# Ordering of the ScalarE and VectorE reads of the shared MI bank around the layer-0 expert boost

A Trainium2 kernel in raw Bass, reviewed for correctness before it was run.

## The reference

~~~python
import numpy as np
import jax
import jax.numpy as jnp
def _softmax(x, axis=-1):
    return jax.nn.softmax(x, axis=axis)
def _gelu(x):
    return jax.nn.gelu(x, approximate=True)
def _silu(x):
    return jax.nn.silu(x)
def _sigmoid(x):
    return jax.nn.sigmoid(x)
def _layernorm(x, axis=-1, eps=1e-05):
    m = jnp.mean(x, axis=axis, keepdims=True)
    v = jnp.var(x, axis=axis, keepdims=True)
    return (x - m) / jnp.sqrt(v + eps)
def _scatter_add(tgt, idx, src, axis=0):
    return tgt.at[idx].add(src)
def _segment_sum(src, seg, n):
    return jax.ops.segment_sum(src, seg, n)
kernel_name = 'mk_seq_postln_d2_jaxref_r8_4e1522'
def setup_inputs(seed: int=0):
    np.random.seed(seed)
    _w = jnp.asarray
    def _L0_attn_setup():
        import jax, jax.numpy as jnp
        import numpy as np
        D_MODEL = 128
        NUM_HEADS = 16
        D_HEAD = D_MODEL // NUM_HEADS
        key = jax.random.key(seed)
        ks = jax.random.split(key, 5)
        B, T = (4, 256)
        x = jax.random.normal(ks[0], (B, T, D_MODEL), dtype=jnp.float32)
        s = 1.0 / np.sqrt(D_MODEL)
        W_qkv = jax.random.uniform(ks[1], (3 * D_MODEL, D_MODEL), jnp.float32, -s, s)
        b_qkv = jax.random.uniform(ks[2], (3 * D_MODEL,), jnp.float32, -s, s)
        W_out = jax.random.uniform(ks[3], (D_MODEL, D_MODEL), jnp.float32, -s, s)
        b_out = jax.random.uniform(ks[4], (D_MODEL,), jnp.float32, -s, s)
        return {'x': x, 'W_qkv': W_qkv, 'b_qkv': b_qkv, 'W_out': W_out, 'b_out': b_out}
    _L0_attn_in = _L0_attn_setup()
    def _L0_ffn_setup():
        import jax, jax.numpy as jnp
        import numpy as np
        D = 128
        E = 8
        H = 256
        TOP_K = 2
        ALPHA = 0.5
        LN_EPS = 1e-05
        def _experts_all(x, W1, b1, W2, b2):
            h = jax.nn.relu(jnp.einsum('bld,edh->eblh', x, W1) + b1[:, None, None, :])
            return jnp.einsum('eblh,ehd->ebld', h, W2) + b2[:, None, None, :]
        def _selected_expert(x, expert_idx, W1, b1, W2, b2):
            oh = jax.nn.one_hot(expert_idx, E, dtype=x.dtype)
            return jnp.einsum('ebld,ble->bld', _experts_all(x, W1, b1, W2, b2), oh)
        def _layer_norm(x, gamma, beta):
            mu = jnp.mean(x, axis=-1, keepdims=True)
            var = jnp.mean(jnp.square(x - mu), axis=-1, keepdims=True)
            return (x - mu) * jax.lax.rsqrt(var + LN_EPS) * gamma + beta
        key = jax.random.key(seed)
        ks = jax.random.split(key, 8)
        x = jax.random.normal(ks[0], (2, 256, D), dtype=jnp.float32)
        gate_W = jax.random.normal(ks[1], (D, E), dtype=jnp.float32) * 0.02
        gate_b = jnp.zeros((E,), dtype=jnp.float32)
        W1 = jax.random.normal(ks[2], (E, D, H), dtype=jnp.float32) * 0.02
        b1 = jnp.zeros((E, H), dtype=jnp.float32)
        W2 = jax.random.normal(ks[3], (E, H, D), dtype=jnp.float32) * 0.02
        b2 = jnp.zeros((E, D), dtype=jnp.float32)
        ln_gamma = jnp.ones((D,), dtype=jnp.float32)
        ln_beta = jnp.zeros((D,), dtype=jnp.float32)
        return {'x': x, 'gate_W': gate_W, 'gate_b': gate_b, 'W1': W1, 'b1': b1, 'W2': W2, 'b2': b2, 'ln_gamma': ln_gamma, 'ln_beta': ln_beta}
    _L0_ffn_in = _L0_ffn_setup()
    def _L1_attn_setup():
        import jax, jax.numpy as jnp
        import numpy as np
        DIM = 128
        HEADS = 16
        HEAD_DIM = DIM // HEADS
        def feature_map(x):
            return jnp.where(x > 0, x + 1.0, jnp.exp(x))
        key = jax.random.key(seed)
        ks = jax.random.split(key, 11)
        B, N, D = (4, 1024, DIM)
        s = 1.0 / np.sqrt(D)
        inp = {'x': jax.random.normal(ks[0], (B, N, D), dtype=jnp.float32), 'wg_w': jax.random.normal(ks[1], (D, D), dtype=jnp.float32) * s, 'wg_b': jnp.zeros((D,), dtype=jnp.float32), 'wq_w': jax.random.normal(ks[2], (D, D), dtype=jnp.float32) * s, 'wq_b': jnp.zeros((D,), dtype=jnp.float32), 'wk_w': jax.random.normal(ks[3], (D, D), dtype=jnp.float32) * s, 'wk_b': jnp.zeros((D,), dtype=jnp.float32), 'wv_w': jax.random.normal(ks[4], (D, D), dtype=jnp.float32) * s, 'wv_b': jnp.zeros((D,), dtype=jnp.float32), 'out_w': jax.random.normal(ks[5], (D, D), dtype=jnp.float32) * s, 'out_b': jnp.zeros((D,), dtype=jnp.float32)}
        return inp
    _L1_attn_in = _L1_attn_setup()
    def _L1_ffn_setup():
        import jax, jax.numpy as jnp
        import numpy as np
        E, K, D = (8, 2, 128)
        B, S = (2, 512)
        def _layernorm(x, g, b, eps=1e-06):
            m = jnp.mean(x, axis=-1, keepdims=True)
            v = jnp.var(x, axis=-1, keepdims=True)
            return (x - m) * jax.lax.rsqrt(v + eps) * g + b
        key = jax.random.key(seed)
        ks = jax.random.split(key, 6)
        n = lambda k, shape, scale: jax.random.normal(k, shape, jnp.float32) * scale
        return {'x': n(ks[0], (B, S, D), 1.0), 'gate_w': n(ks[1], (D, E), 0.02), 'w1': n(ks[2], (E, D, 2 * D), 0.02), 'b1': jnp.zeros((E, 2 * D), jnp.float32), 'w2': n(ks[3], (E, 2 * D, D), 0.02), 'b2': jnp.zeros((E, D), jnp.float32), 'ln_g': jnp.ones((E, D), jnp.float32), 'ln_b': jnp.zeros((E, D), jnp.float32)}
    _L1_ffn_in = _L1_ffn_setup()
    _d = {'L0_attn_x': _L0_attn_in['x'], 'L0_attn_W_qkv': _L0_attn_in['W_qkv'], 'L0_attn_b_qkv': _L0_attn_in['b_qkv'], 'L0_attn_W_out': _L0_attn_in['W_out'], 'L0_attn_b_out': _L0_attn_in['b_out'], 'L0_ffn_gate_W': _L0_ffn_in['gate_W'], 'L0_ffn_gate_b': _L0_ffn_in['gate_b'], 'L0_ffn_W1': _L0_ffn_in['W1'], 'L0_ffn_b1': _L0_ffn_in['b1'], 'L0_ffn_W2': _L0_ffn_in['W2'], 'L0_ffn_b2': _L0_ffn_in['b2'], 'L0_ffn_ln_gamma': _L0_ffn_in['ln_gamma'], 'L0_ffn_ln_beta': _L0_ffn_in['ln_beta'], 'L1_attn_wg_w': _L1_attn_in['wg_w'], 'L1_attn_wg_b': _L1_attn_in['wg_b'], 'L1_attn_wq_w': _L1_attn_in['wq_w'], 'L1_attn_wq_b': _L1_attn_in['wq_b'], 'L1_attn_wk_w': _L1_attn_in['wk_w'], 'L1_attn_wk_b': _L1_attn_in['wk_b'], 'L1_attn_wv_w': _L1_attn_in['wv_w'], 'L1_attn_wv_b': _L1_attn_in['wv_b'], 'L1_attn_out_w': _L1_attn_in['out_w'], 'L1_attn_out_b': _L1_attn_in['out_b'], 'L1_ffn_gate_w': _L1_ffn_in['gate_w'], 'L1_ffn_w1': _L1_ffn_in['w1'], 'L1_ffn_b1': _L1_ffn_in['b1'], 'L1_ffn_w2': _L1_ffn_in['w2'], 'L1_ffn_b2': _L1_ffn_in['b2'], 'L1_ffn_ln_g': _L1_ffn_in['ln_g'], 'L1_ffn_ln_b': _L1_ffn_in['ln_b']}
    _x0 = _d['L0_attn_x']
    _d['L0_attn_x'] = jax.random.normal(jax.random.fold_in(jax.random.key(seed), 1), (8, 256, 128), dtype=_x0.dtype)
    del _x0
    return _d
def reference(L0_attn_x, L0_attn_W_qkv, L0_attn_b_qkv, L0_attn_W_out, L0_attn_b_out, L0_ffn_gate_W, L0_ffn_gate_b, L0_ffn_W1, L0_ffn_b1, L0_ffn_W2, L0_ffn_b2, L0_ffn_ln_gamma, L0_ffn_ln_beta, L1_attn_wg_w, L1_attn_wg_b, L1_attn_wq_w, L1_attn_wq_b, L1_attn_wk_w, L1_attn_wk_b, L1_attn_wv_w, L1_attn_wv_b, L1_attn_out_w, L1_attn_out_b, L1_ffn_gate_w, L1_ffn_w1, L1_ffn_b1, L1_ffn_w2, L1_ffn_b2, L1_ffn_ln_g, L1_ffn_ln_b):
    def _L0_attn_ref(x, W_qkv, b_qkv, W_out, b_out):
        import jax, jax.numpy as jnp
        import numpy as np
        D_MODEL = 128
        NUM_HEADS = 16
        D_HEAD = D_MODEL // NUM_HEADS
        B, T, C = x.shape
        H, Dh = (NUM_HEADS, D_HEAD)
        scale = jnp.sqrt(jnp.asarray(Dh, dtype=x.dtype))
        qkv = x @ W_qkv.T + b_qkv
        qkv = qkv.reshape(B, T, 3, H, Dh)
        q = qkv[:, :, 0].transpose(0, 2, 1, 3)
        k = qkv[:, :, 1].transpose(0, 2, 1, 3)
        v = qkv[:, :, 2].transpose(0, 2, 1, 3)
        attn = jnp.einsum('bhqd,bhkd->bhqk', q, k) / scale
        attn = jax.nn.softmax(attn, axis=-1)
        out = jnp.einsum('bhqk,bhkd->bhqd', attn, v)
        out = out.transpose(0, 2, 1, 3).reshape(B, T, C)
        return out @ W_out.T + b_out
    def _L0_ffn_ref(x, gate_W, gate_b, W1, b1, W2, b2, ln_gamma, ln_beta):
        import jax, jax.numpy as jnp
        import numpy as np
        D = 128
        E = 8
        H = 256
        TOP_K = 2
        ALPHA = 0.5
        LN_EPS = 1e-05
        def _experts_all(x, W1, b1, W2, b2):
            h = jax.nn.relu(jnp.einsum('bld,edh->eblh', x, W1) + b1[:, None, None, :])
            return jnp.einsum('eblh,ehd->ebld', h, W2) + b2[:, None, None, :]
        def _selected_expert(x, expert_idx, W1, b1, W2, b2):
            oh = jax.nn.one_hot(expert_idx, E, dtype=x.dtype)
            return jnp.einsum('ebld,ble->bld', _experts_all(x, W1, b1, W2, b2), oh)
        def _layer_norm(x, gamma, beta):
            mu = jnp.mean(x, axis=-1, keepdims=True)
            var = jnp.mean(jnp.square(x - mu), axis=-1, keepdims=True)
            return (x - mu) * jax.lax.rsqrt(var + LN_EPS) * gamma + beta
        residual = x
        gate_logits = jnp.einsum('bld,de->ble', x, gate_W) + gate_b
        gate_weights = jax.nn.softmax(gate_logits, axis=-1)
        topk_vals, topk_idx = jax.lax.top_k(gate_weights, TOP_K)
        boost = jax.lax.stop_gradient(x)
        outs = []
        for i in range(TOP_K):
            eo = _selected_expert(boost, topk_idx[:, :, i], W1, b1, W2, b2)
            outs.append(eo)
            if i < TOP_K - 1:
                boost = boost + ALPHA * jax.lax.stop_gradient(eo)
        fused = sum((topk_vals[:, :, i:i + 1] * outs[i] for i in range(TOP_K)))
        return _layer_norm(residual + fused, ln_gamma, ln_beta)
    def _L1_attn_ref(x, wg_w, wg_b, wq_w, wq_b, wk_w, wk_b, wv_w, wv_b, out_w, out_b):
        import jax, jax.numpy as jnp
        import numpy as np
        DIM = 128
        HEADS = 16
        HEAD_DIM = DIM // HEADS
        def feature_map(x):
            return jnp.where(x > 0, x + 1.0, jnp.exp(x))
        B, N, D = x.shape
        H, Hd = (HEADS, HEAD_DIM)
        q = (x @ wq_w + wq_b).reshape(B, N, H, Hd)
        k = (x @ wk_w + wk_b).reshape(B, N, H, Hd)
        v = (x @ wv_w + wv_b).reshape(B, N, H, Hd)
        gate = jax.nn.sigmoid(x @ wg_w + wg_b)
        q = feature_map(q)
        k = feature_map(k)
        kv = jnp.einsum('bnhd,bnhe->bhde', k, v)
        z = 1.0 / (jnp.einsum('bnhd,bhd->bnh', q, k.sum(axis=1)) + 1e-06)
        scores = jnp.einsum('bnhd,bhde,bnh->bnhe', q, kv, z)
        out = scores.reshape(B, N, D)
        return gate * out @ out_w + out_b
    def _L1_ffn_ref(x, gate_w, w1, b1, w2, b2, ln_g, ln_b):
        import jax, jax.numpy as jnp
        import numpy as np
        E, K, D = (8, 2, 128)
        B, S = (2, 512)
        def _layernorm(x, g, b, eps=1e-06):
            m = jnp.mean(x, axis=-1, keepdims=True)
            v = jnp.var(x, axis=-1, keepdims=True)
            return (x - m) * jax.lax.rsqrt(v + eps) * g + b
        orig_shape = x.shape
        xt = x.reshape(-1, orig_shape[-1])
        scores = xt @ gate_w
        ew, ei = jax.lax.top_k(scores, K)
        ew = jax.nn.softmax(ew, axis=-1)
        mask = ei[None, :, :] == jnp.arange(E)[:, None, None]
        wE = jnp.sum(ew[None, :, :] * mask, axis=-1)
        h = jax.nn.gelu(jnp.einsum('td,edf->etf', xt, w1) + b1[:, None, :], approximate=False)
        o = jnp.einsum('etf,efd->etd', h, w2) + b2[:, None, :]
        y = _layernorm(xt[None, :, :] + o, ln_g[:, None, :], ln_b[:, None, :])
        out = jnp.einsum('et,etd->td', wE, y)
        return out.reshape(orig_shape)
    x = L0_attn_x
    x = _layernorm(x + _L0_attn_ref(x, L0_attn_W_qkv, L0_attn_b_qkv, L0_attn_W_out, L0_attn_b_out), axis=-1)
    x = _layernorm(x + _L0_ffn_ref(x, L0_ffn_gate_W, L0_ffn_gate_b, L0_ffn_W1, L0_ffn_b1, L0_ffn_W2, L0_ffn_b2, L0_ffn_ln_gamma, L0_ffn_ln_beta), axis=-1)
    x = _layernorm(x + _L1_attn_ref(x, L1_attn_wg_w, L1_attn_wg_b, L1_attn_wq_w, L1_attn_wq_b, L1_attn_wk_w, L1_attn_wk_b, L1_attn_wv_w, L1_attn_wv_b, L1_attn_out_w, L1_attn_out_b), axis=-1)
    x = _layernorm(x + _L1_ffn_ref(x, L1_ffn_gate_w, L1_ffn_w1, L1_ffn_b1, L1_ffn_w2, L1_ffn_b2, L1_ffn_ln_g, L1_ffn_ln_b), axis=-1)
    return x
_drawn_inputs = setup_inputs
def setup_inputs(seed=0):
    import zlib
    import numpy as np
    out = dict(_drawn_inputs(seed))
    spreads = {'L0_ffn_gate_b': (0.0, 0.612),
     'L0_ffn_b1': (0.0, 0.8),
     'L0_ffn_b2': (0.0, 0.535),
     'L0_ffn_ln_gamma': (1.0, 0.2),
     'L0_ffn_ln_beta': (0.0, 0.1),
     'L1_attn_wg_b': (0.0, 0.8),
     'L1_attn_wq_b': (0.0, 2.0),
     'L1_attn_wk_b': (0.0, 2.0),
     'L1_attn_wv_b': (0.0, 0.1),
     'L1_attn_out_b': (0.0, 0.1),
     'L1_ffn_b1': (0.0, 0.8),
     'L1_ffn_b2': (0.0, 0.288),
     'L1_ffn_ln_g': (1.0, 0.2),
     'L1_ffn_ln_b': (0.0, 0.1)}
    factors = {'L0_ffn_gate_W': 4.125,
     'L0_ffn_W1': 7.972,
     'L0_ffn_W2': 5.979,
     'L1_attn_wq_w': 4.877,
     'L1_attn_wk_w': 2.931,
     'L1_ffn_w1': 4.173,
     'L1_ffn_w2': 3.824}
    for name, (base, spread) in spreads.items():
        noise = np.random.default_rng([zlib.crc32(name.encode()), seed]).standard_normal(out[name].shape)
        drawn = base * np.exp(spread * noise) if base else spread * noise
        out[name] = jnp.asarray(drawn.astype(out[name].dtype))
    for name, factor in factors.items():
        out[name] = (out[name] * factor).astype(out[name].dtype)
    return out
~~~

## The kernel before

This version failed with a data race:

~~~text
PsumBankConflict: PSUM bank conflict (core 0): DVE READ(MI) and the earlier Activation READ(MI) both use PSUM bank 7, partitions 0-31, and nothing orders them: the earlier instruction is Activation instruction #48 and engine DVE is only synchronized with Activation instructions through #47. Two engines may not access one 2048-byte PSUM bank within the same 32-partition quadrant at the same time, reads included and whether or not their bytes overlap (here partitions 0-127 on Activation and 0-127 on DVE): the bank is one single-ported RAM per partition and the hardware does not arbitrate. On trn2 the NEFF runs to completion and NRT reports TRAINIUM_NC_ERROR_TYPE_PSUM_COLLISION (NRT_EXEC_COMPLETED_WITH_ERR, code 1004), a colliding read can return corrupted data and a colliding Activation or DVE write is mostly dropped; measured for every pairing of a PE write, an Activation read or write and a DVE read or write in one block, clean across quadrants and across banks. Order the two with a semaphore wait, or put them on different banks. (neuron-cc's scheduler fences such pairs, in a pass concourse does not run; Tile serializes the accesses to each PSUM bank.)
Prior Instruction I-754 : ACT Activation wait:S[out0T_psum]>=0 out=[dt.float32@eo_set:[[512, 128], [1, 256]]] in=[dt.float32@MI_set:[[512, 128], [1, 256]], 0, 1, 0] func=ActivationFunctionType.Identity  update:S[out0_copied]++1
[cut]
~~~

Parts that the change does not touch are left out, as marked.

~~~python
from contextlib import ExitStack
import concourse.bass as bass
from concourse import mybir
F32 = mybir.dt.float32
F32R = mybir.dt.float32r
U32 = mybir.dt.uint32
ALU = mybir.AluOpType
ACT = mybir.ActivationFunctionType
AX_X = mybir.AxisListType.X
P = 128
D = 128
HEADS = 16
DH = D // HEADS
EXPERTS = 8
HID = 256
PAIRS = EXPERTS // 2
POOL_LOW1 = (1, 3, 4, 5)
POOLED = 3
HH = HID // P
SEQS = 8
T = 256
TT = T // P
G = 4
QD = 4
PIECES = 4
SCALE = 1.0 / float(DH) ** 0.5
BIG = 1.0e30
INFO = 32
LN_EPS = 1e-5
LN_EPS_EXPERT = 1e-6
NINF = EXPERTS * HID + D
PACK_A = [("wqk", 2 * D), ("bqk", 2), ("wv", D), ("ident", P)]
PACK_B = [("wo", D), ("g0w", EXPERTS), ("iota", EXPERTS), ("blockmask", P), ("wq1", D), ("bq1", 1),
          ("wkvg", 3 * D), ("wout", D), ("g1w", EXPERTS), ("b1b", EXPERTS * HH), ("b2t", EXPERTS), ("lowrows", 1)]
ROW_A = [("bv", D)]
ROW_B = [("bo", D), ("g0b", EXPERTS), ("gam0", D), ("bet0", D), ("bkvg", 3 * D), ("bout", D),
         ("lng", EXPERTS * D)]
def build(nc, xT, xtok, pack_a, pack_b, row_a, row_b, lnb, info, w1a, w2a, w1b, w2b, out):
    with ExitStack() as ctx:
        def sb(name, shape, dt=F32):
            return ctx.enter_context(nc.sbuf_tensor(name, shape, dt))
        def bank(name):
            return ctx.enter_context(nc.psum_tensor(name, [P, 512], F32))
# ... lines 44 to 81 left out
        PRING = 8
# ... lines 83 to 102 left out
        HRING = 4
# ... lines 104 to 122 left out
        KVG = sb("KVG", [P, TT, 3 * D + 2])
        kf = sb("kf", [P, TT, D])
        den1 = sb("den1", [P, TT, HEADS])
        BD = sb("BD", [P, D + HEADS])
# ... lines 127 to 144 left out
        GRING = 2
        gf = sb("gf", [P, GRING, HH * T])
        oT1 = sb("oT1", [P, 2, 2 * T])
        V = sb("V", [P, TT, EXPERTS, D])
# ... lines 149 to 170 left out
        HIGH = [W1H[0][:], W2H[0][:], W1H[1][:], W2H[1][:]]
        LOW = [W1L[0][:], W2L[0][:], W1L[1][:], W2L[1][:]]
# ... lines 173 to 175 left out
        SA = [bank(f"SA{n}") for n in range(2)]
        SB = [bank(f"SB{n}") for n in range(2)]
        PA = bank("PA")
        Z = [bank(f"Z{n}") for n in range(2)]
        MI = bank("MI")
        stacks = nc.dram_tensor("stacks", [2, QD, PIECES, 32, T], F32)
        q_stack, k_stack = stacks[0], stacks[1]
        sem, per_sequence = {}, {}
        for name, per in (
# ... lines 185 to 194 left out
                ("hid0_psum", 2 * EXPERTS), ("hid0_high", 2 * EXPERTS), ("hid0_low", 2 * EXPERTS - POOLED), ("hid0_low_pool", POOLED), ("hid0_relu", POOLED),
                ("out0_psum", 2 * EXPERTS), ("out0_copied", 2), ("boosted", 3), ("out0T_psum", 1),
                ("moe0_norm", 18), ("moe0_power", 2), ("xbet_done", 1), ("x2_done", TT),
                ("x2T_psum", 1), ("x2T_done", 1), ("q1_psum", 1), ("kvg_psum", TT), ("q1_min", 1),
# ... lines 199 to 211 left out
            sem[name] = ctx.enter_context(nc.semaphore(name))
# ... lines 213 to 248 left out
                for r in (0, 2):
                    sp.dma_start(q_stack[:, r], qkH[:, 0].bitcast(F32)).then_inc(sem["stack_out"], 16)
                for r in (0, 1):
                    sp.dma_start(k_stack[:, r], qkH[:, 1].bitcast(F32)).then_inc(sem["stack_out"], 16)
                sp.wait_ge(sem["qk_low"], count("qk_low", b, 2))
                sp.dma_start(q_stack[:, 1], qkL[:, 0].bitcast(F32)).then_inc(sem["stack_out"], 16)
                sp.dma_start(k_stack[:, 2], qkL[:, 1].bitcast(F32)).then_inc(sem["stack_out"], 16)
                sp.wait_ge(sem["stack_out"], count("stack_out", b, 16 * 6))
                sp.wait_ge(sem["exp_psum"], count("exp_psum", b - 1, HEADS))
                sp.dma_start(Qs[:].rearrange("p g t -> p (g t)").bitcast(F32),
                             q_stack.rearrange("i r (d g) t -> (i r d) (g t)", g=G)).then_inc(sem["stack_in"], 16)
                for i in range(QD):
                    sp.dma_start(Km[32 * i:32 * i + 32, i].rearrange("p g t -> p (g t)").bitcast(F32),
                                 k_stack[i].rearrange("r (d g) t -> (r d) (g t)", g=G)).then_inc(sem["stack_in"], 16)
            def store(b):
                sp.wait_ge(sem["res_done"], count("res_done", b, TT))
                sp.dma_start(out[b], res[:]).then_inc(sem["stored"], 16)
            sp.dma_start(packA[:], pack_a).then_inc(sem["near_consts"], 16)
            load_x(0)
            sp.dma_start(rowA[:], row_a[None, :].broadcast_to([P, row_a.shape[0]])).then_inc(sem["near_consts"], 16)
            sp.wait_ge(sem["filled"], 1)
            sp.dma_start(q_stack[:, PIECES - 1].rearrange("i (a b) t -> i a (b t)", a=8),
                         Km[0:32, QD - 1].rearrange("p g t -> p (g t)").bitcast(F32)).then_inc(sem["stack_filled"], 16)
            sp.dma_start(k_stack[:, PIECES - 1].rearrange("i (a b) t -> i a (b t)", a=8),
                         Mx[0:32].rearrange("p g a b -> p (g a b)")).then_inc(sem["stack_filled"], 16)
            sp.wait_ge(sem["stack_filled"], 16 * 2)
            sp.wait_ge(sem["km_cleared"], 1)
            stack(0)
            load_x(1)
            for n, source in enumerate((w2a, w1b)):
                sp.wait_ge(sem["raw_split"], n + 1)
                sp.dma_start(rawW, source).then_inc(sem["raw_in"], 16)
            stack(1)
            sp.wait_ge(sem["raw_split"], 3)
            sp.dma_start(rawW, w2b).then_inc(sem["raw_in"], 16)
            sp.dma_start(Lnb[:], lnb).then_inc(sem["raw_in"], 16)
            load_x(2)
            stack(2)
            load_x(3)
            stack(3)
            with sp.Fori(2, SEQS - 2) as t:
                load_x(t + 2)
                store(t - 2)
                stack(t + 2)
            for b in range(SEQS - 4, SEQS):
                store(b)
            sp.wait_ge(sem["stored"], 16 * SEQS)
        @block.gpsimd
        def _(pool):
            pool.memset(Mx[:].rearrange("p g a b -> p (g a b)"), 1.0).then_inc(sem["cleared"], 1)
            pool.wait_ge(sem["cleared"], 1)
            pool.memset(Km[:, QD - 1].rearrange("p g t -> p (g t)").bitcast(F32), 0.0).then_inc(sem["filled"], 1)
            pool.memset(Km[:, 0:QD - 1].rearrange("p i g t -> p (i g t)").bitcast(F32),
                        0.0).then_inc(sem["km_cleared"], 1)
            pool.memset(Vst[:].rearrange("p a b c -> p (a b c)"), 0.0).then_inc(sem["cleared"], 1)
            pool.memset(route[:].rearrange("p a b c -> p (a b c)"), 0.0).then_inc(sem["cleared"], 1)
            pool.wait_ge(sem["cleared"], 3)
            pool.memset(Vst[:, :, :, DH:DH + 1], 1.0).then_inc(sem["filled"], 1)
            pool.memset(route[:, :, :, 16:18], 1.0).then_inc(sem["filled"], 1)
            pool.memset(mhalf[:], -0.5).then_inc(sem["filled"], 1)
            pool.memset(KVG[:, :, 3 * D:3 * D + 2], 1.0).then_inc(sem["filled"], 1)
            pool.wait_ge(sem["stack_filled"], 16 * 2)
            pool.memset(Mx[:].rearrange("p g a b -> p (g a b)"), 0.0).then_inc(sem["filled"], 1)
            def split_low(k):
                pool.wait_ge(sem["raw_high"], k + 1)
                pool.tensor_tensor(LOW[k], rawW, HIGH[k].bitcast(F32), ALU.subtract).then_inc(sem["raw_split"], 1)
            def gelu_low(b, e):
                pool.wait_ge(sem["hid1_high"], count("hid1_high", b, e + 1))
                pool.tensor_tensor(hL[:, e % HRING], gf[:, e % GRING], hH[:, e % HRING].bitcast(F32),
                                   ALU.subtract).then_inc(sem["hid1_low_pool"], 1)
            def relu_low(b, n):
                k = n // 2
                pool.wait_ge(sem["hid0_high"], count("hid0_high", b, n + 1))
                pool.tensor_tensor(hL[:, n % HRING], gf[:, k % GRING], hH[:, n % HRING].bitcast(F32),
                                   ALU.subtract).then_inc(sem["hid0_low_pool"], 1)
            def power(target, variance, name):
                pool.tensor_tensor(target, variance, mhalf[:, 0:variance.shape[1]], ALU.pow).then_inc(sem[name], 1)
            def lin_power(b):
                pool.wait_ge(sem["lin_norm"], count("lin_norm", b, 6))
                pool.wait_ge(sem["x3_done"], count("x3_done", b - 1, TT))
                power(rsC[:], mvC[:, :, 1], "lin_power")
            def turn(t):
                z, l, m, a = t - 2, t - 1, t, t + 1
                if only(t, -1):
                    split_low(0)
                    pool.wait_ge(sem["consts"], 16 * 2)
                if has(a):
                    pool.wait_ge(sem["x_in"], count("x_in", a, 32))
                    pool.wait_ge(sem["x1_done"], count("x1_done", a - 1, TT))
                    pool.tensor_tensor(xb[:], xto[:], Bo[:, None, :].broadcast_to([P, TT, D]),
                                       ALU.add).then_inc(sem["xb_done"], 1)
                if only(t, -1):
                    split_low(1)
                    split_low(2)
                if has(l):
                    pool.wait_ge(sem["x2_done"], count("x2_done", l, TT))
                    pool.wait_ge(sem["x3_done"], count("x3_done", l - 1, TT))
                    pool.tensor_tensor(xob[:], x2[:], Bout[:, None, :].broadcast_to([P, TT, D]),
                                       ALU.add).then_inc(sem["xob_done"], 1)
                if has(m):
                    relu_low(m, 1)
                    pool.wait_ge(sem["x1_done"], count("x1_done", m, TT))
                    pool.wait_ge(sem["x2_done"], count("x2_done", m - 1, TT))
                    pool.tensor_tensor(xbet[:], x1[:], Bet0[:, None, :].broadcast_to([P, TT, D]),
                                       ALU.add).then_inc(sem["xbet_done"], 1)
                if has(z):
                    pool.wait_ge(sem["expert_norm"], count("expert_norm", z, 21))
                    power(rsD[:], vrD[:], "expert_power")
                if has(m):
                    relu_low(m, 3)
                if has(z):
                    pool.wait_ge(sem["expert_norm"], count("expert_norm", z, 23))
                    pool.sem_inc(sem["held"], 1)
                    for n in range(EXPERTS * only(t, SEQS + 1), TT * EXPERTS):
                        tt, e = divmod(n, EXPERTS)
                        if n == 6 and has(m):
                            relu_low(m, 5)
                        pool.tensor_scalar(V[:, tt, e], V[:, tt, e], aD[:, n:n + 1], cD[:, n:n + 1],
                                           ALU.mult, ALU.add).then_inc(sem["expert_scaled"], 1)
                elif has(m):
                    relu_low(m, 5)
                if only(t, 0):
                    split_low(3)
                if has(z):
                    for tt in range(only(t, SEQS + 1), TT):
                        if tt == 1 and has(l) and not has(m):
                            lin_power(l)
                        scaled = (tt + 1 - only(t, SEQS + 1)) * EXPERTS
                        pool.wait_ge(sem["expert_scaled"], count("expert_scaled", z, scaled))
                        pool.tensor_tensor(V[:, tt], V[:, tt], Lng, ALU.mult).then_inc(sem["expert_gamma"], 1)
                if has(l) and has(m):
                    lin_power(l)
                if has(z):
                    pool.wait_ge(sem["last_norm"], count("last_norm", z, 7))
                    power(rsE[:], mvE[:, :, 1], "last_power")
                if has(m):
                    pool.wait_ge(sem["moe0_norm"], count("moe0_norm", m, 9))
                    pool.wait_ge(sem["moe0_norm"], count("moe0_norm", m - 1, 11))
                    power(rsB[:, 0], mvB[:, 0, :, 1], "moe0_power")
                if has(l):
                    gelu_low(l, 1)
                if has(a):
                    pool.wait_ge(sem["attn_norm"], count("attn_norm", a, 6))
                    pool.wait_ge(sem["x1_done"], count("x1_done", a - 1, TT))
                    power(rsA[:], mvA[:, :, 1], "attn_power")
                if has(m):
                    pool.wait_ge(sem["moe0_norm"], count("moe0_norm", m, 18))
                    pool.wait_ge(sem["x2_done"], count("x2_done", m - 1, TT))
                    power(rsB[:, 1], mvB[:, 1, :, 1], "moe0_power")
                if has(l):
                    for e in POOL_LOW1[1:]:
                        gelu_low(l, e)
            for t in range(-1, 2):
                turn(t)
            with pool.Fori(2, SEQS - 2) as t:
                turn(t)
            for t in range(SEQS - 2, SEQS + 2):
                turn(t)
        @block.scalar
        def _(act):
            def qk_high(b):
                act.wait_ge(sem["qk_psum"], count("qk_psum", b, 1))
                act.wait_ge(sem["stack_out"], count("stack_out", b - 1, 16 * 6))
                for a in range(2):
                    act.activation(qkH[:, a], MI[:, a * T:(a + 1) * T], ACT.Identity,
                                   bias=Bqk[:, a:a + 1]).then_inc(sem["qk_high"], 1)
            def attn_exp(b, h):
                act.wait_ge(sem["exp_psum"], count("exp_psum", b, h + 1))
                if h < PRING:
                    act.wait_ge(sem["pv_psum"], count("pv_psum", b - 1, (HEADS - PRING + h) // QD + 1))
                else:
                    act.wait_ge(sem["pv_psum"], count("pv_psum", b, (h - PRING) // QD + 1))
                act.activation(Pt[:, h % PRING], SB[h % 2][:], ACT.Exp, scale=SCALE).then_inc(sem["exp_done"], 1)
            def o_copy(b, j):
                act.wait_ge(sem["pv_psum"], count("pv_psum", b, 2 * j + 2))
                act.wait_ge(sem["o_psum"], count("o_psum", b - 1, TT))
                act.wait_ge(sem["out1T_psum"], count("out1T_psum", b - 3, PAIRS))
                act.activation(Ot[:, 2 * j:2 * j + 2].rearrange("p g t -> p (g t)"), PA[:],
                               ACT.Identity).then_inc(sem["o_copied"], 1)
            def relu_high(b, n):
                act.wait_ge(sem["hid0_psum"], count("hid0_psum", b, n + 1))
                if by_pool(n):
                    k = n // 2
                    if k >= GRING:
                        act.wait_ge(sem["hid0_low_pool"], count("hid0_low_pool", b, k - GRING + 1))
                    else:
                        low, step = low1(EXPERTS - GRING + k)
                        act.wait_ge(sem[low], count(low, b - 2, step))
                    act.activation(gf[:, k % GRING], Z[n % 2][:], ACT.Relu).then_inc(sem["hid0_relu"], 1)
                    act.wait_ge(sem["hid0_relu"], count("hid0_relu", b, k + 1))
                if n >= HRING:
                    act.wait_ge(sem["out0_psum"], count("out0_psum", b, n - HRING + 1))
                else:
                    act.wait_ge(sem["out1_psum"], count("out1_psum", b - 2, EXPERTS - HRING + n + 1))
                if by_pool(n):
                    act.activation(hH[:, n % HRING], gf[:, k % GRING], ACT.Identity).then_inc(sem["hid0_high"], 1)
                else:
                    act.activation(hH[:, n % HRING], Z[n % 2][:], ACT.Relu).then_inc(sem["hid0_high"], 1)
            def out_copy(b, r):
                act.wait_ge(sem["out0_psum"], count("out0_psum", b, (r + 1) * EXPERTS))
                act.wait_ge(sem["out0T_psum"], count("out0T_psum", b - 1, 1))
                act.activation(eo[:, r], MI[:, 0:T], ACT.Identity).then_inc(sem["out0_copied"], 1)
            def gelu(b, e):
                act.wait_ge(sem["hid1_psum"], count("hid1_psum", b, e + 1))
                if e >= GRING:
                    low, step = low1(e - GRING)
                    act.wait_ge(sem[low], count(low, b, step))
                elif has(b + 1):
                    act.wait_ge(sem["hid0_low_pool"], count("hid0_low_pool", b + 1, POOLED))
                else:
                    low, step = low1(EXPERTS - GRING + e)
                    act.wait_ge(sem[low], count(low, b - 1, step))
                for hh in range(HH):
                    act.activation(gf[:, e % GRING, hh * T:(hh + 1) * T], Z[e % 2][:, hh * T:(hh + 1) * T],
                                   ACT.Gelu, bias=B1b[:, e, hh:hh + 1]).then_inc(sem["hid1_gelu"], 1)
            def gelu_high(b, e):
                act.wait_ge(sem["hid1_gelu"], count("hid1_gelu", b, 2 * e + 2))
                if e >= HRING:
                    act.wait_ge(sem["out1_psum"], count("out1_psum", b, e - HRING + 1))
                elif has(b + 1):
                    act.wait_ge(sem["out0_psum"], count("out0_psum", b + 1, 2 * EXPERTS - HRING + e + 1))
                else:
                    act.wait_ge(sem["out1_psum"], count("out1_psum", b - 1, EXPERTS - HRING + e + 1))
                act.activation(hH[:, e % HRING], gf[:, e % GRING], ACT.Identity).then_inc(sem["hid1_high"], 1)
            def out1_copy(b, e):
                act.wait_ge(sem["out1_psum"], count("out1_psum", b, e + 1))
                if e >= 4:
                    act.wait_ge(sem["out1T_psum"], count("out1T_psum", b, e // 2 - 1))
                elif has(b + 2):
                    act.wait_ge(sem["o_psum"], count("o_psum", b + 2, TT))
                else:
                    act.wait_ge(sem["out1T_psum"], count("out1T_psum", b - 1, PAIRS - 1 + e // 2))
                act.activation(oT1[:, e // 2 % 2, (e % 2) * T:(e % 2 + 1) * T], SA[e % 2][:, 0:T], ACT.Identity,
                               bias=B2t[:, e:e + 1]).then_inc(sem["out1_copied"], 1)
            def attn_out(b):
                act.wait_ge(sem["oT_psum"], count("oT_psum", b, 1))
                act.wait_ge(sem["attn_psum"], count("attn_psum", b - 1, 1))
                act.activation(AoT[:], PA[:, 0:T], ACT.Identity).then_inc(sem["oT_done"], 1)
            def router0_in(b):
                act.wait_ge(sem["x1T_psum"], count("x1T_psum", b, 1))
                act.wait_ge(sem["boosted"], count("boosted", b - 1, 3))
                act.wait_ge(sem["hid0_psum"], count("hid0_psum", b - 1, EXPERTS))
                act.activation(x1f[:], PA[:, 0:T], ACT.Identity).then_inc(sem["x1T_high"], 1)
                act.activation(x1H[:], PA[:, 0:T], ACT.Identity).then_inc(sem["x1T_high"], 1)
            def router0_route(b):
                act.wait_ge(sem["route_psum"], count("route_psum", b, 1))
                act.wait_ge(sem["out0_psum"], count("out0_psum", b - 1, 2 * EXPERTS))
                act.activation(both(rm[:]), PA[0:INFO, :], ACT.Identity).then_inc(sem["route_done"], 1)
            def router0_exp(b):
                act.wait_ge(sem["pick0"], count("pick0", b, 6))
                act.wait_ge(sem["value0"], count("value0", b - 1, 3))
                act.activation(both(e0[:]), both(dl0[:]), ACT.Exp).then_inc(sem["gate0_exp"], 1)
            def lin_copy(b):
                act.wait_ge(sem["x2T_psum"], count("x2T_psum", b, 1))
                act.wait_ge(sem["linout_psum"], count("linout_psum", b - 1, 1))
                act.activation(xcf[:], SB[0][:, 0:T], ACT.Identity).then_inc(sem["x2T_done"], 1)
            def lin_queries(b):
                act.wait_ge(sem["q1_min"], count("q1_min", b, 1))
                act.wait_ge(sem["gate1_psum"], count("gate1_psum", b - 1, 1))
                act.activation(eq[:], uq, ACT.Exp).then_inc(sem["q1_exp"], 1)
                act.activation(pq[:], SB[0][:, T:2 * T], ACT.Relu, bias=Bq1).then_inc(sem["q1_exp"], 1)
            def lin_keys(b):
                act.wait_ge(sem["k1_min"], count("k1_min", b, 1))
                act.activation(both(ek[:]), both(uk[:]), ACT.Exp).then_inc(sem["kg_exp"], 1)
                act.activation(tg[:], KVG[:, :, 0:D], ACT.Tanh, scale=0.5).then_inc(sem["kg_exp"], 1)
            def lin_gated(b):
                act.wait_ge(sem["linT_psum"], count("linT_psum", b, 1))
                act.activation(gT[:], SA[0][:, 0:T], ACT.Identity).then_inc(sem["linT_done"], 1)
            def router1_in(b):
                act.wait_ge(sem["x3T_psum"], count("x3T_psum", b, 1))
                act.wait_ge(sem["hid1_psum"], count("hid1_psum", b - 1, EXPERTS))
                act.activation(x3f[:], SA[1][:, 0:T], ACT.Identity).then_inc(sem["x3T_high"], 1)
                act.activation(x3H[:], SA[1][:, 0:T], ACT.Identity).then_inc(sem["x3T_high"], 1)
            def router1_exp(b):
                act.wait_ge(sem["pick1"], count("pick1", b, 6))
                act.wait_ge(sem["weight1"], count("weight1", b - 1, 3))
                act.activation(e1[:], dl1[:], ACT.Exp).then_inc(sem["pick1_exp"], 1)
            def weights(b):
                act.wait_ge(sem["weightsT_psum"], count("weightsT_psum", b, 1))
                act.wait_ge(sem["beta_psum"], count("beta_psum", b - 1, 1))
                act.activation(wET[:], MI[0:EXPERTS, 0:T], ACT.Identity).then_inc(sem["weightsT_done"], 1)
            def split_high(k):
                act.wait_ge(sem["raw_in"], 16 * (k + 1) if k < 3 else 16 * 5)
                act.activation(HIGH[k], rawW, ACT.Identity).then_inc(sem["raw_high"], 1)
            def turn(t):
                l, m, a, n = t - 1, t, t + 1, t + 2
                if has(m):
                    router0_exp(m)
                for e in range(EXPERTS):
                    if has(m):
                        relu_high(m, e)
                    if has(l):
                        if e == 0:
                            lin_copy(l)
                        if e == 4:
                            lin_queries(l)
                        if e == 5:
                            lin_keys(l)
                    if only(t, -1) and e == 0:
                        split_high(1)
                        split_high(2)
                    if only(t, 0) and e == 4:
                        split_high(3)
                if has(m):
                    out_copy(m, 0)
                if only(t, -1):
                    qk_high(n)
                for e in range(EXPERTS):
                    if has(m):
                        relu_high(m, EXPERTS + e)
                    if has(a):
                        attn_exp(a, 2 * e)
                        attn_exp(a, 2 * e + 1)
                        if e == 6:
                            o_copy(a, 0)
                    if has(l):
                        if e == 2:
                            lin_gated(l)
                        if e == 6:
                            router1_in(l)
                if has(l):
                    router1_exp(l)
                if has(m):
                    out_copy(m, 1)
                if has(l):
                    act.wait_ge(sem["gelu_table"], count("gelu_table", l, 0))
                    act.activation(early[:], mhalf[:, 0:1], ACT.Gelu).then_inc(sem["gelu_table"], 1)
                if has(a):
                    o_copy(a, 1)
                for e in range(EXPERTS):
                    if has(l):
                        gelu(l, e)
                    if e == 3 and has(a):
                        router0_in(a)
                    if has(l):
                        gelu_high(l, e)
                        if e >= 2:
                            out1_copy(l, e - 2)
                    if e == 0 and has(a):
                        attn_out(a)
                    if e == 3 and has(n) and has(m):
                        qk_high(n)
                    if e == 5 and has(a):
                        router0_route(a)
                if has(l):
                    out1_copy(l, EXPERTS - 2)
                    out1_copy(l, EXPERTS - 1)
                if has(l):
                    weights(l)
            act.wait_ge(sem["near_consts"], 32)
            act.dma_start(packB[:], pack_b).then_inc(sem["consts"], 16)
            act.dma_start(rowB[:], row_b[None, :].broadcast_to([P, row_b.shape[0]])).then_inc(sem["consts"], 16)
            act.dma_start(infoRaw, info).then_inc(sem["info_in"], 16)
            act.dma_start(rawW, w1a).then_inc(sem["raw_in"], 16)
            qk_high(0)
            act.wait_ge(sem["info_in"], 16)
            act.activation(infoW[:], infoRaw, ACT.Identity).then_inc(sem["info_high"], 1)
            split_high(0)
            act.wait_ge(sem["info_split"], 1)
            for t in range(-1, 2):
                turn(t)
            with act.Fori(2, SEQS - 2) as t:
                turn(t)
            for t in range(SEQS - 2, SEQS + 2):
                turn(t)
        @block.tensor
        def _(pe):
            def project(b):
                pe.wait_ge(sem["x_in"], count("x_in", b, 32))
                if has(b - 2):
                    pe.wait_ge(sem["moe0_norm"], count("moe0_norm", b - 2, 4))
                else:
                    pe.wait_ge(sem["v_done"], count("v_done", b - 1, 2))
                for a in range(2):
                    last = pe.matmul(MI[:, a * T:(a + 1) * T], Wqk[:, a], xTs[:], start=True, stop=True)
                last.then_inc(sem["qk_psum"], 1)
            def project_values(b):
                pe.wait_ge(sem["qk_low"], count("qk_low", b, 2))
                for tt in range(TT):
                    last = pe.matmul(MI[:, tt * D:(tt + 1) * D], xTs[:, tt * P:(tt + 1) * P], Wv,
                                     start=True, stop=True)
                last.then_inc(sem["v_psum"], 1)
            def max_scores(b, h):
                g, i = divmod(h, QD)
                if h == 0:
                    pe.wait_ge(sem["stack_in"], count("stack_in", b, 16 * (1 + QD)))
                if h < 2:
                    pe.wait_ge(sem["out1_copied"], count("out1_copied", b - 3, EXPERTS))
                else:
                    pe.wait_ge(sem["max_done"], count("max_done", b, h - 1 if h < 12 else h))
                for tt in range(TT):
                    last = pe.matmul(max_bank(h)[:, tt * T:(tt + 1) * T], Qs[:, g, tt * P:(tt + 1) * P],
                                     Km[:, i, g], start=True, stop=True)
                last.then_inc(sem["max_psum"], 1)
            def negmax(b, j):
                pe.wait_ge(sem["negmax"], count("negmax", b, 3 * j + 3))
                pe.wait_ge(sem["max_done"], count("max_done", b, (11, HEADS)[j]))
                for g in (2 * j, 2 * j + 1):
                    for tt in range(TT):
                        at = (g % 2) * T + tt * P
                        last = pe.transpose(SA[j][:, at:at + P], Mx[:, g, tt], idn)
# ... lines 650 to 713 left out
            def hidden0(b, n):
# ... lines 715 to 719 left out
                if n == EXPERTS:
                    pe.wait_ge(sem["boosted"], count("boosted", b, 1))
                if n >= 2:
                    low, step = low0(n - 2)
# ... lines 724 to 727 left out
                for hh in range(HH):
# ... lines 729 to 734 left out
                    if n == EXPERTS and hh == 0:
                        pe.wait_ge(sem["boosted"], count("boosted", b, 3))
                    last = pe.matmul(z, W1H[0][:, e, w], rest[:], start=False, stop=True)
                last.then_inc(sem["hid0_psum"], 1)
# ... lines 739 to 993 left out
        def _(dve):
# ... lines 995 to 1114 left out
            def boost(b):
                dve.wait_ge(sem["out0_psum"], count("out0_psum", b, EXPERTS))
                dve.wait_ge(sem["hid0_psum"], count("hid0_psum", b - 1, 2 * EXPERTS))
                for target in (x2H, x2f):
                    dve.scalar_tensor_tensor(out=target[:], in0=MI[:, 0:T], scalar=0.5, in1=x1f[:], op0=ALU.mult,
                                             op1=ALU.add).then_inc(sem["boosted"], 1)
                dve.wait_ge(sem["boosted"], count("boosted", b, 2))
                dve.tensor_tensor(x2L[:], x2f[:], x2H[:].bitcast(F32), ALU.subtract).then_inc(sem["boosted"], 1)
            def moe0_stats(b):
                dve.wait_ge(sem["out0T_psum"], count("out0T_psum", b, 1))
# ... lines 1125 to 1417 left out
def kernel(**inputs):
# ... lines 1419 to 1436 left out
    blocks = {
# ... lines 1438 to 1441 left out
        "iota": np.tile(np.arange(EXPERTS, dtype=np.float32), (P, 1)),
# ... lines 1443 to 1477 left out
    for name, value in sent.items():
        value = np.ascontiguousarray(value)
        arrays[f"in_{name}"] = value
        args.append(nc.dram_tensor(f"in_{name}", value.shape, mybir.dt.from_np(value.dtype),
                                   kind="ExternalInput").ap())
    args.append(nc.dram_tensor("out_0", (SEQS, P, TT, D), F32, kind="ExternalOutput").ap())
# ... lines 1484 to 1488 left out
~~~

## The change

After the first pass over the eight layer-0 experts, the mixed output sits in PSUM bank `MI`. VectorE's `boost` reads it twice to build the second-pass input in `x2H` and `x2f`, and ScalarE's `out_copy(b, 0)` evacuates it to `eo`. The change makes the ScalarE copy wait until both VectorE reads have completed, so the two engines use the bank one after the other. VectorE goes first because the second expert pass depends on its result.

~~~diff
--- before.py
+++ after.py
@@ -445,8 +445,10 @@
                 else:
                     act.activation(hH[:, n % HRING], Z[n % 2][:], ACT.Relu).then_inc(sem["hid0_high"], 1)
             def out_copy(b, r):
                 act.wait_ge(sem["out0_psum"], count("out0_psum", b, (r + 1) * EXPERTS))
+                if r == 0:
+                    act.wait_ge(sem["boosted"], count("boosted", b, 2))
                 act.wait_ge(sem["out0T_psum"], count("out0T_psum", b - 1, 1))
                 act.activation(eo[:, r], MI[:, 0:T], ACT.Identity).then_inc(sem["out0_copied"], 1)
             def gelu(b, e):
                 act.wait_ge(sem["hid1_psum"], count("hid1_psum", b, e + 1))
~~~

## The check

The check is the build for the chip, then a run in the instruction-level simulator with its race detector on. The run must end, and the outputs must be finite and agree with the reference within bounds. The ways it can end:

A. it passes
B. a data race: two accesses to the same memory (SBUF, PSUM or DRAM) that nothing orders, a PSUM bank conflict among them
C. a semaphore race: a wait that different increments can meet, or an increment or clear that is not ordered with a wait and can change what the wait sees
D. deadlock or hang: instructions wait on each other for ever, whether the build finds the cycle, the simulator stops, or the run times out
E. NaN or inf turns up in an output or on the way
F. wrong values: finite, but they differ from the reference by more than the check allows
G. a read of memory that was never written or still holds another tile's data, or an access out of bounds
H. the build refuses the kernel: no space, an operand or instruction that the hardware rules do not allow, or a check of the builder such as low-precision accumulation
I. the chip stops the program with an error

## The review, before the run

**The reported conflict.** `out_copy(b, 0)` and `boost(b)` were both released by `out0_psum` reaching `count("out0_psum", b, EXPERTS)`. Both read `MI[:, 0:T]` on partitions 0-127. The Trainium skill's PSUM page counts reads against reads in one bank and quadrant as a collision, so an order is required.

The new wait is `act.wait_ge(sem["boosted"], count("boosted", b, 2))`. `boost` increments `boosted` once per `scalar_tensor_tensor` over `(x2H, x2f)`, and these are its only two MI reads. The third increment belongs to `x2L`, which reads SBUF only. Value 2 is therefore exactly "both MI reads completed". The increments are attached to the reading instructions.

**Counts.** `("boosted", 3)` gives 3 increments per sequence. The wait is for 3b+2: 2 for b=0 and 23 of 24 for b=7. The visible increments all come from `boost` on VectorE, in order, so no other increment can satisfy the wait early. The same `count` form with symbolic `b` is already used for `boosted` inside the loop.

**Deadlock.** `boost(b)` waits on `out0_psum` for eight experts and on `hid0_psum` of b-1. Neither needs `out_copy(b, 0)`.

The VectorE code ahead of `boost` is hidden. When `has(m)` holds, however, ScalarE's next work after this copy is `relu_high(m, EXPERTS)`. That waits for `hid0_psum` 9, which TensorE gives only after `pe.wait_ge(sem["boosted"], count("boosted", b, 3))`. ScalarE could not get past this point before `boost` in the old version either.

The only new edge is therefore `boost` before `out0_copied` 1. The natural consumer of that value is TensorE's first second-pass write into MI, which needs `hidden0(b, 8)` and hence `boosted` 3. No cycle appears. In turn -1 there is no m, so the copy is not issued.

**MI after the copy.**
- Second-pass writes by TensorE follow `boosted` 3, so VectorE's reads are covered. ScalarE's read needs an `out0_copied` 1 wait in hidden TensorE code. The copy now runs later, so that wait matters, but it was needed before as well.
- `out_copy(b, 1)` needs no boost wait: the `out0_psum` 16 it waits for already lies behind `boosted` 3.
- The next visible VectorE phase, `moe0_stats`, waits for `out0T_psum`, which follows TensorE's use of `eo`.
- `project(b)` waits for `moe0_norm` of b-2 before it writes MI again.
- `eo` is protected from overwrite by the kept `out0T_psum` wait on b-1.

**Other bank sharing, as far as shown.**
- `router0_in` and `router1_in` make both their copies on ScalarE.
- `lin_queries` waits for `q1_min` before it reads `SB[0]`.
- In `hidden0`, from n = 2 on, Z banks are reused only after `low0(n - 2)`.
- `qk_high` for b=0 and b=1, and the first attention with its router, come before the failing instruction (Activation #48) in ScalarE's order, so the detector had probably passed them.

**Numerics, shapes, initialisation.** The copy has the same operands and values; MI is not rewritten between the two readers. Nothing new is read uninitialised. The added wait is an ordinary sequencer wait, so the build has no new operand to refuse.

**Least trusted place.** The earlier run stopped in turn 0, before the second expert pass, the linear attention, the GELU experts and `weights`. Their MI, SA and SB hand-offs are largely in hidden code, and a second unordered ScalarE/VectorE pair could surface there. The consistent pattern in the visible code makes this a minority outcome.

Chances: A 0.77, B 0.13, C 0.02, D 0.03, E 0.01, F 0.02, G 0.01, H 0.005, I 0.005.

Forecast: A.

## The result

The version passed the check.

## Why

**The earlier run names the fault.** The previous version stopped on a `PsumBankConflict`: a VectorE read of `MI` against an earlier ScalarE read in bank 7, partitions 0-127. The ScalarE instruction carried `wait:S[out0T_psum]>=0` and `update:S[out0_copied]++1`. Only `out_copy` increments `out0_copied` in the ScalarE code, and a bound of 0 fits `count("out0T_psum", b - 1, 1)` at b=0.

**Which copy it was.** Both `out_copy(0, 0)` and `out_copy(0, 1)` have that wait, so the instruction number decides.
- Before the first turn ScalarE issues four `dma_start` calls and four activations: two in `qk_high(0)`, one for `infoW`, one in `split_high(0)`.
- Turn -1 adds two splits, two in `qk_high(1)`, sixteen exponentials, two `o_copy`, one `attn_out`, two in `router0_in` and one in `router0_route`: 26.
- Turn 0 then issues `router0_exp`, eight `relu_high` with three additional activations for the pooled experts, and `split_high(3)`: 13.

That makes 47 instructions, so `out_copy(0, 0)` is the 48th, which matches "#48". The match assumes that the tool counts DMA starts and not waits. `out_copy(0, 1)` comes 26 instructions later.

**What orders the pair now.** `boost` makes two reads of `MI`, one for each of `(x2H, x2f)`, and each ends in `.then_inc(sem["boosted"], 1)`. The third increment belongs to `x2L`, which reads only SBUF. With `("boosted", 3)`, the new line `act.wait_ge(sem["boosted"], count("boosted", b, 2))` waits for 2 at b=0, 5 at b=1 and 23 at b=7. Each value is reached exactly when both reads of that sequence have completed.

Small slips would have broken it. A count of 1 leaves the `x2f` read unordered and the same conflict possible. `b - 1` in place of `b` is already met by the previous sequence and orders nothing. Either slip is not run.

**Why the wait does not block for ever.** On ScalarE the copy stands before `relu_high(m, EXPERTS)`. That call waits for the ninth `hid0_psum`, which TensorE gives only after `pe.wait_ge(sem["boosted"], count("boosted", b, 3))`. ScalarE therefore already had to wait for `boost` one step later. `boost` itself waits for `out0_psum` of the first pass and `hid0_psum` of b-1, and neither depends on this copy. Had `boost` also been made to wait for `out0_copied`, the two engines would have waited for each other; not run.

**Why one copy is enough.** `out_copy(b, 1)` waits for sixteen `out0_psum`. It also stands behind `relu_high(b, EXPERTS)` in ScalarE's order, whose ninth `hid0_psum` comes after `boosted` 3, so the two reads in `boost` are over by then.

**MI's next writer.** The second-pass output needs `hH` from `relu_high(b, EXPERTS)`, which stands after `out_copy(b, 0)` in ScalarE's order. That chain orders the copy before each `MI` write that uses this `hH`; it does not cover a write that needs no `hH`, such as a bias product, if TensorE's code has one. An explicit wait on `out0_copied` in TensorE's code is not printed.

**What stays unsettled.** The passing run covers every remaining hand-off of `MI`, `SA`, `SB`, `PA` and `Z`. It does not show which line orders each of those whose waits are not printed. The cost of the added wait is not measured.

## On a chip

The page "PSUM — Partial Sum Buffer" of the Trainium skill reports that ScalarE and VectorE reads colliding in one bank and quadrant raise the error on trn2, so the added order matters there too. Whether the chip's table-based `Exp`, `Gelu` and `Tanh`, followed by top-2 expert choices, stay within the bounds is not run.

## The review in hindsight

The forecast was right. Two steps decided it. The first was matching the count of 2 to exactly the two `MI` reads in `boost`. The second was seeing that ScalarE's following `relu_high(m, EXPERTS)` already depended on `boosted` 3, so the copy itself was all that came to depend on `boost`.

Two places were looser than the code allowed. The review said "ScalarE's read needs an `out0_copied` 1 wait in hidden TensorE code". An explicit wait is not the only possible order. The second-pass output consumes `hH` from an activation that stands behind the copy in ScalarE's own order, and that chain could have been named as a second order, though with TensorE's code left out it does not close the point.

The review also took the failing instruction to be the first-pass copy without counting. `out_copy(0, 1)` has the same `out0T_psum` wait and the same increment at b=0. Counting ScalarE's instructions to 48 would have settled which one it was, and would have shown how far the earlier run got.

## What to carry to other kernels

When two engines read one PSUM bank within the same 32-partition quadrant after the same producer, order the reads as strictly as writes: the detector reported this pair although neither instruction wrote the bank. Set the wait to the increment of the last instruction that touches the bank, counting the reads one by one, and not merely to the first increment of the phase. Before adding such a wait, look at the waiter's next instruction, to see whether it already depends on the same phase, and check that nothing the phase needs, directly or through a third engine, comes from the delayed instruction or from work behind it.
